# Threshold that selects between the fast and the row-max softmax path, and the TensorE side of the row-max search

A Trainium2 kernel in raw Bass, reviewed for correctness before it was run.

## The reference

~~~python
import numpy as np
import jax
import jax.numpy as jnp
def _softmax(x, axis=-1):
    return jax.nn.softmax(x, axis=axis)
def _gelu(x):
    return jax.nn.gelu(x, approximate=True)
def _silu(x):
    return jax.nn.silu(x)
def _sigmoid(x):
    return jax.nn.sigmoid(x)
def _layernorm(x, axis=-1, eps=1e-05):
    m = jnp.mean(x, axis=axis, keepdims=True)
    v = jnp.var(x, axis=axis, keepdims=True)
    return (x - m) / jnp.sqrt(v + eps)
def _scatter_add(tgt, idx, src, axis=0):
    return tgt.at[idx].add(src)
def _segment_sum(src, seg, n):
    return jax.ops.segment_sum(src, seg, n)
kernel_name = 'mk_prb_d1_jaxref_r4_f01439'
def setup_inputs(seed: int=0):
    np.random.seed(seed)
    _w = jnp.asarray
    def _L0_attn_setup():
        import jax, jax.numpy as jnp
        import numpy as np
        D_MODEL = 256
        NUM_HEADS = 16
        D_K = D_MODEL // NUM_HEADS
        ROPE_THETA = 10000.0
        def _apply_rope(t):
            S, dk = (t.shape[-2], t.shape[-1])
            inv_freq = 1.0 / ROPE_THETA ** (jnp.arange(0, dk, 2) / dk)
            angles = jnp.outer(jnp.arange(S), inv_freq)
            cos = jnp.repeat(jnp.cos(angles), 2, axis=-1).astype(t.dtype)
            sin = jnp.repeat(jnp.sin(angles), 2, axis=-1).astype(t.dtype)
            t_even = t[..., 0::2]
            t_odd = t[..., 1::2]
            t_rot = jnp.stack([-t_odd, t_even], axis=-1).reshape(t.shape)
            return t * cos + t_rot * sin
        key = jax.random.key(seed)
        kx, kq, kk, kv, ko = jax.random.split(key, 5)
        B, S = (4, 512)
        std = (2.0 / (D_MODEL + D_MODEL)) ** 0.5
        def w(k):
            return jax.random.truncated_normal(k, -3.0, 3.0, (D_MODEL, D_MODEL), jnp.float32) * std
        return {'x': jax.random.normal(kx, (B, S, D_MODEL), jnp.float32), 'Wq': w(kq), 'Wk': w(kk), 'Wv': w(kv), 'Wo': w(ko)}
    _L0_attn_in = _L0_attn_setup()
    def _L0_ffn_setup():
        import jax, jax.numpy as jnp
        import numpy as np
        B, S, H, E = (2, 512, 256, 16)
        key = jax.random.key(seed)
        k0, k1, k2, k3 = jax.random.split(key, 4)
        tokens = jax.random.normal(k0, (B, S, H), dtype=jnp.float32)
        gate_w = jax.random.normal(k1, (E, H), dtype=jnp.float32) * H ** (-0.5)
        expert_w = jax.random.normal(k2, (E, H, H), dtype=jnp.float32) * H ** (-0.5)
        expert_b = jax.random.normal(k3, (E, H), dtype=jnp.float32) * 0.01
        return {'tokens': tokens, 'gate_w': gate_w, 'expert_w': expert_w, 'expert_b': expert_b}
    _L0_ffn_in = _L0_ffn_setup()
    _d = {'L0_attn_x': _L0_attn_in['x'], 'L0_attn_Wq': _L0_attn_in['Wq'], 'L0_attn_Wk': _L0_attn_in['Wk'], 'L0_attn_Wv': _L0_attn_in['Wv'], 'L0_attn_Wo': _L0_attn_in['Wo'], 'L0_ffn_gate_w': _L0_ffn_in['gate_w'], 'L0_ffn_expert_w': _L0_ffn_in['expert_w'], 'L0_ffn_expert_b': _L0_ffn_in['expert_b']}
    _x0 = _d['L0_attn_x']
    _d['L0_attn_x'] = jax.random.normal(jax.random.fold_in(jax.random.key(seed), 1), (8, 1024, 256), dtype=_x0.dtype)
    del _x0
    return _d
def reference(L0_attn_x, L0_attn_Wq, L0_attn_Wk, L0_attn_Wv, L0_attn_Wo, L0_ffn_gate_w, L0_ffn_expert_w, L0_ffn_expert_b):
    def _L0_attn_ref(x, Wq, Wk, Wv, Wo):
        import jax, jax.numpy as jnp
        import numpy as np
        D_MODEL = 256
        NUM_HEADS = 16
        D_K = D_MODEL // NUM_HEADS
        ROPE_THETA = 10000.0
        def _apply_rope(t):
            S, dk = (t.shape[-2], t.shape[-1])
            inv_freq = 1.0 / ROPE_THETA ** (jnp.arange(0, dk, 2) / dk)
            angles = jnp.outer(jnp.arange(S), inv_freq)
            cos = jnp.repeat(jnp.cos(angles), 2, axis=-1).astype(t.dtype)
            sin = jnp.repeat(jnp.sin(angles), 2, axis=-1).astype(t.dtype)
            t_even = t[..., 0::2]
            t_odd = t[..., 1::2]
            t_rot = jnp.stack([-t_odd, t_even], axis=-1).reshape(t.shape)
            return t * cos + t_rot * sin
        B, S, D = x.shape
        H, dk = (NUM_HEADS, D_K)
        q = jnp.einsum('bsi,io->bso', x, Wq).reshape(B, S, H, dk).swapaxes(1, 2)
        k = jnp.einsum('bsi,io->bso', x, Wk).reshape(B, S, H, dk).swapaxes(1, 2)
        v = jnp.einsum('bsi,io->bso', x, Wv).reshape(B, S, H, dk).swapaxes(1, 2)
        q = _apply_rope(q)
        k = _apply_rope(k)
        scores = jnp.einsum('bhqd,bhkd->bhqk', q, k) / dk ** 0.5
        causal = jnp.tril(jnp.ones((S, S), dtype=bool))
        scores = jnp.where(causal, scores, -jnp.inf)
        attn = jax.nn.softmax(scores, axis=-1)
        out = jnp.einsum('bhqk,bhkd->bhqd', attn, v)
        out = out.swapaxes(1, 2).reshape(B, S, D)
        return jnp.einsum('bsi,io->bso', out, Wo)
    def _L0_ffn_ref(tokens, gate_w, expert_w, expert_b):
        import jax, jax.numpy as jnp
        import numpy as np
        B, S, H, E = (2, 512, 256, 16)
        b, s, h = tokens.shape
        logits = jnp.einsum('bsh,eh->bse', tokens, gate_w)
        weights = jax.nn.softmax(logits, axis=-1)
        top2_w, top2_idx = jax.lax.top_k(weights, 2)
        flat = tokens.reshape(b * s, h)
        flat_w = top2_w.reshape(b * s, 2)
        flat_idx = top2_idx.reshape(b * s, 2)
        y = jax.nn.relu(jnp.einsum('nh,edh->ned', flat, expert_w) + expert_b[None, :, :])
        sel = jnp.take_along_axis(y, flat_idx[:, :, None], axis=1)
        out = jnp.sum(sel * flat_w[:, :, None], axis=1)
        return out.reshape(b, s, h)
    x = L0_attn_x
    xn = _layernorm(x, axis=-1)
    x = x + _L0_attn_ref(xn, L0_attn_Wq, L0_attn_Wk, L0_attn_Wv, L0_attn_Wo) + _L0_ffn_ref(xn, L0_ffn_gate_w, L0_ffn_expert_w, L0_ffn_expert_b)
    return x
_drawn_inputs = setup_inputs
def setup_inputs(seed=0):
    import zlib
    import numpy as np
    out = dict(_drawn_inputs(seed))
    spreads = {}
    factors = {'L0_ffn_expert_b': 26.919}
    for name, (base, spread) in spreads.items():
        noise = np.random.default_rng([zlib.crc32(name.encode()), seed]).standard_normal(out[name].shape)
        drawn = base * np.exp(spread * noise) if base else spread * noise
        out[name] = jnp.asarray(drawn.astype(out[name].dtype))
    for name, factor in factors.items():
        out[name] = (out[name] * factor).astype(out[name].dtype)
    return out
~~~

## The kernel before

This version passed the check below.

Parts that the change does not touch are left out, as marked.

~~~python
from contextlib import ExitStack
import numpy as np
import concourse.bass as bass
from concourse import mybir
F32 = mybir.dt.float32
BF16 = mybir.dt.bfloat16
I32 = mybir.dt.int32
ALU = mybir.AluOpType
ACT = mybir.ActivationFunctionType
X = mybir.AxisListType.X
ds = bass.ds
P = 128
B, S, D = 8, 1024, 256
H, DK = 16, 16
G = 4
HG = H // G
GD = HG * DK
C = D // P
TB = S // P
T = B * TB
N = B * S
E = 16
MT = 2 * N // P + E
PAIRS = MT // 2
PU = 6
B_MOE, B_COMB = 2, 5
B_LAST = B - 1
CU = 4
assert (B_COMB - B_MOE) * G * PU == PAIRS
HALF = S // 2
SCALE = DK ** -0.5
SAFE = 60.0
NORM2 = SAFE / SCALE
BIG = -3.0e38
EPS = 1e-5
STEPS = [(1, j) for j in range(8)] + [(0, j) for j in range(4)]
NS = len(STEPS)
EX = 2 * NS
MK = NS - 4
SLOTS_Q = [0, 0, 0, 1, 1, 2]
SLOTS_K = [0, 1, 2, 0, 1, 0]
CREDIT = 2
MASK0 = S - P
MASKW = MASK0 + S
SLOW = TB * HG * 2
SLOW_PE = SLOW + 1
SLOW_DVE = 2 * SLOW + 6
NLOAD = 7
def first_q(k):
    hf, j = STEPS[k]
    return max(HALF * hf, P * j)
def width(k):
    return HALF * (STEPS[k][0] + 1) - first_q(k)
def is_diag(k):
    hf, j = STEPS[k]
    return j * P >= HALF * hf
def wait(eng, sem, value):
    if isinstance(value, int) and value <= 0:
        return
    eng.wait_ge(sem, value)
def wait_apart(eng, sem, value, tick):
    eng.wait_ge(sem, value)
    eng.sem_inc(tick, 1)
def build(nc, a):
    xnt_d = nc.dram_tensor("xnt_scratch", [B, P, C, S], F32, kind="Internal").ap()
    xn_d = nc.dram_tensor("xn_scratch", [N, D], F32, kind="Internal").ap()
    h_d = nc.dram_tensor("h_scratch", [N, D], F32, kind="Internal").ap()
    y_d = nc.dram_tensor("y_scratch", [MT * P, D], F32, kind="Internal").ap()
    list_d = nc.dram_tensor("list_scratch", [P * MT, 1], I32, kind="Internal").ap()
    part_d = [nc.dram_tensor(f"part_scratch{i}", [3, 2, DK, HG * S], BF16, kind="Internal").ap() for i in range(2)]
    max_d = [nc.dram_tensor(f"max_scratch{i}", [3, HG, TB, P], BF16, kind="Internal").ap() for i in range(2)]
    x_rows = a["x"].rearrange("b s d -> (b s) d")
    out_rows = a["out"].rearrange("b s d -> (b s) d")
    with ExitStack() as ctx:
        def sb(name, shape, dt=F32, to=ctx):
            return to.enter_context(nc.sbuf_tensor(name, shape, dt))
        def sem(name):
            return ctx.enter_context(nc.semaphore(name))
        ident = sb("ident", [P, P])
        identb = sb("identb", [P, P], BF16)
        headsum = sb("headsum", [P, 2 * HG], BF16)
        wv = sb("wv", [P, C, D])
        wo = sb("wo", [P, C, D])
        wqk = sb("wqk", [P, G, C, P])
        cosT = sb("cosT", [P, S])
        sinT = sb("sinT", [P, S])
        w_top = sb("w_top", [P, 2, T])
        y_row = sb("y_row", [P, 2, T], I32)
        list_at = sb("list_at", [P, 2, T], I32)
        token = sb("token", [P, T], I32)
        tile_expert = sb("tile_expert", [1, MT], I32)
        zero_i = sb("zero_i", [P, MT], I32)
        masks = sb("masks", [P, MASKW], BF16)
        s_const = sem("s_const")
        s_made = sem("s_made")
        s_tick = sem("s_tick")
        with ExitStack() as p1:
            def sb1(name, shape, dt=F32):
                return sb(name, shape, dt, p1)
            def ps1(name, shape, dt=F32):
                return p1.enter_context(nc.psum_tensor(name, shape, dt))
            gate = sb1("gate", [P, C, E])
            xin = [sb1(f"xin{i}", [P, TB, D]) for i in range(2)]
            xt = [sb1(f"xt_out{i}", [P, C, S]) for i in range(2)]
            stat = sb1("stat", [P, TB, 6])
            mv = sb1("mv", [P, TB, 2])
            vareps = sb1("vareps", [P, TB])
            std = sb1("std", [P, TB])
            rstd = sb1("rstd", [P, TB])
            logit = sb1("logit", [P, T, E])
            iota_e = sb1("iota_e", [P, E])
            iota_m = sb1("iota_m", [1, MT])
            ones_b = sb1("ones_b", [P, P], BF16)
            upper_b = sb1("upper_b", [P, P], BF16)
            constf = sb1("constf", [P, P])
            work = [sb1(f"work{i}", [P, T, E]) for i in range(3)]
            hot = [sb1(f"hot{i}", [P, T, E]) for i in range(2)]
            hotb = sb1("hotb", [P, T, E], BF16)
            top = [sb1(f"top{i}", [P, T]) for i in range(2)]
            pick = sb1("pick", [P, T])
            den = sb1("den", [P, T])
            rden = sb1("rden", [P, T])
            onesT = sb1("onesT", [P, T])
            cnt = sb1("cnt", [P, E])
            cnt_i = sb1("cnt_i", [P, E], I32)
            nt_f = sb1("nt_f", [P, E])
            inc = sb1("inc", [P, E])
            base = sb1("base", [P, E])
            ones_e = sb1("ones_e", [P, E])
            posf = sb1("posf", [P, 2, T])
            lo_i = sb1("lo_i", [P, 2, T], I32)
            hi_i = sb1("hi_i", [P, 2, T], I32)
            at_f = sb1("at_f", [P, 2, T])
            ge = sb1("ge", [1, MT, E])
            te_f = sb1("te_f", [1, MT])
            turn = [ps1(f"turn{i}", [P, 4, P]) for i in range(4)]
            lg = ps1("lg", [P, TB, E])
            rank = ps1("rank", [P, 2, T // 2, E])
            s_x = [sem(f"s_x{i}") for i in range(2)]
            s_var = sem("s_var")
            s_std = sem("s_std")
            s_ln = sem("s_ln")
            s_turn = sem("s_turn")
            s_xt = sem("s_xt")
            s_lg = sem("s_lg")
            s_lgc = sem("s_lgc")
            s_xn_st = [sem(f"s_xn_st{i}") for i in range(2)]
            s_xt_st = [sem(f"s_xt_st{i}") for i in range(2)]
            s_r = sem("s_r")
            s_ract = sem("s_ract")
            s_rpe = sem("s_rpe")
            s_zero = sem("s_zero")
            s_list0 = sem("s_list0")
            with nc.Block() as block:
                @block.sync
                def _(sp):
                    sp.dma_start(xin[0][:], a["x"][0].rearrange("(t p) d -> p t d", p=P)).then_inc(s_x[0], 16)
                    sp.dma_start(xin[1][:], a["x"][1].rearrange("(t p) d -> p t d", p=P)).then_inc(s_x[1], 16)
                    sp.dma_start(ident[:], a["ident"]).then_inc(s_const, 16)
                    sp.dma_start(constf[:], a["upper"]).then_inc(s_const, 16)
                    sp.dma_start(gate[:], a["gate_wT"].rearrange("(c p) e -> p c e", p=P)).then_inc(s_const, 16)
                    sp.dma_start(iota_e[:], a["iota_e"]).then_inc(s_const, 16)
                    sp.dma_start(iota_m[:], a["iota_m"]).then_inc(s_const, 16)
                    sp.dma_start(work[0][:, 0, 0:2 * HG], a["headsum"]).then_inc(s_const, 16)
                    sp.dma_start(wv[:], a["Wv"].rearrange("(c p) n -> p c n", p=P)).then_inc(s_const, 16)
                    sp.dma_start(wo[:], a["Wo"].rearrange("(c p) n -> p c n", p=P)).then_inc(s_const, 16)
                    sp.dma_start(wqk[:], a["Wqk"]).then_inc(s_const, 16)
                    sp.dma_start(cosT[:], a["cosT"]).then_inc(s_const, 16)
                    sp.dma_start(sinT[:], a["sinT"]).then_inc(s_const, 16)
                    sp.dma_start(xt[1][:].rearrange("p c s -> p (c s)")[:, 0:MASKW], a["masks"]).then_inc(s_const, 16)
                    sp.wait_ge(s_zero, 1)
                    sp.dma_start(list_d.rearrange("(p m) o -> p (m o)", p=P), zero_i[:]).then_inc(s_list0, 16)
                    def turn_over(i, more):
                        for par in range(2):
                            n = 2 * i + par
                            wait_apart(sp, s_ln, n + 1, s_tick)
                            sp.dma_start(xn_d[ds(n * S, S)].rearrange("(t p) d -> p t d", p=P), xin[par][:]).then_inc(s_xn_st[par], 16)
                            wait_apart(sp, s_xt, n * 4 + 4, s_tick)
                            sp.dma_start(xnt_d[ds(n, 1)].rearrange("o p c s -> p (o c) s"), xt[par][:]).then_inc(s_xt_st[par], 16)
                            if more:
                                wait_apart(sp, s_xn_st[par], 16 * (i + 1), s_tick)
                                sp.dma_start(xin[par][:], a["x"][ds(n + 2, 1)].rearrange("o (t p) d -> p (o t) d", p=P)).then_inc(s_x[par], 16)
                    with sp.Fori(0, B // 2 - 1) as i:
                        turn_over(i, True)
                    turn_over(B // 2 - 1, False)
                    for par in range(2):
                        sp.wait_ge(s_xn_st[par], 16 * (B // 2))
                        sp.wait_ge(s_xt_st[par], 16 * (B // 2))
                    sp.wait_ge(s_const, 16 * 12)
                    sp.wait_ge(s_list0, 16)
                @block.gpsimd
                def _(pool):
                    pool.memset(zero_i[:], 0).then_inc(s_zero, 1)
                    pool.iota(token[:], pattern=[[P, T]], base=0, channel_multiplier=1)
                    pool.memset(ones_b[:], 1.0)
                    pool.memset(onesT[:], 1.0)
                    pool.memset(ones_e[:], 1.0).then_inc(s_made, 1)
                @block.vector
                def _(dve):
                    dve.wait_ge(s_const, 16 * 12)
                    dve.wait_ge(s_made, 1)
                    dve.tensor_copy(identb[:], ident[:])
                    dve.tensor_copy(upper_b[:], constf[:])
# ... lines 204 to 284 left out
                    then(dve.tensor_reduce(te_f[:], ge[:, :, 0:E - 1], X, ALU.add))
                    then(dve.tensor_copy(tile_expert[:], te_f[:]))
                N_HOT, N_SUB = 12, 14
                @block.tensor
                def _(pe):
                    pe.wait_ge(s_const, 16 * 12)
                    with pe.Fori(0, B // 2) as i:
                        for par in range(2):
                            n = 2 * i + par
                            pe.wait_ge(s_ln, n + 1)
                            for q in range(4):
                                pe.wait_ge(s_xt, 4 * n)
                                for t in range(2):
                                    for c in range(C):
                                        last = pe.transpose(turn[q][:, 2 * t + c, :], xin[par][:, 2 * q + t, c * P:(c + 1) * P], ident[:])
                                last.then_inc(s_turn, 1)
                            pe.wait_ge(s_xt, 4 * n + 4)
                            pe.wait_ge(s_lgc, 2 * n)
                            for t in range(TB):
                                for c in range(C):
                                    last = pe.matmul(lg[:, t, :], xt[par][:, c, t * P:(t + 1) * P], gate[:, c, :], start=(c == 0), stop=(c == C - 1))
                            last.then_inc(s_lg, 1)
                    pe.wait_ge(s_r, N_HOT)
                    for hh in range(2):
                        rhs = hotb[:, hh * T // 2:(hh + 1) * T // 2, :]
                        pe.matmul(rank[:, hh], upper_b[:], rhs, start=True, stop=True)
                        last = pe.matmul(turn[2 + hh][:].rearrange("p a b -> p (a b)"), ones_b[:], rhs, start=True, stop=True)
                    last.then_inc(s_rpe, 1)
                @block.scalar
                def _(act):
                    def copy_out(i, first):
                        for par in range(2):
                            n = 2 * i + par
                            act.wait_ge(s_var, 3 * n + 3)
                            act.activation(std[:], vareps[:], ACT.Sqrt).then_inc(s_std, 1)
                            if not first:
                                act.wait_ge(s_xt_st[par], 16 * i)
                                act.wait_ge(s_lg, n - 1)
                            for q in range(4):
                                act.wait_ge(s_turn, 4 * n + q + 1)
                                act.activation(xt[par][:].rearrange("p c (t s) -> p t c s", s=P)[:, 2 * q:2 * q + 2],
                                               turn[q][:].rearrange("p (t c) s -> p t c s", c=C), ACT.Copy).then_inc(s_xt, 1)
                    copy_out(0, True)
                    with act.Fori(1, B // 2) as i:
                        copy_out(i, False)
                    act.wait_ge(s_r, N_SUB)
                    act.activation(work[2][:], work[2][:], ACT.Exp).then_inc(s_ract, 1)
                    act.activation(pick[:], pick[:], ACT.Exp).then_inc(s_ract, 1)
        xT = sb("xT", [P, C, S])
        rot_a = sb("rot_a", [P, S])
        rot_b = sb("rot_b", [P, S])
        qk = sb("qk", [P, S])
        parts = sb("parts", [P, 3, S], BF16)
        squares = sb("squares", [P, S], BF16)
        q_op = [sb(f"q_op{i}", [P, HG, S], BF16) for i in range(2)]
        k_op = [sb(f"k_op{i}", [P, HG, S], BF16) for i in range(2)]
        v_op = [sb(f"v_op{i}", [P, TB, HG, 2 * DK]) for i in range(2)]
        prob = [sb(f"prob{i}", [P, HG, HALF]) for i in range(3)]
        o_t = [sb(f"o_t{i}", [P, HALF]) for i in range(2)]
        inv = sb("inv", [P, 4, HG])
        attn = sb("attn", [P, TB, D])
        attn_t = sb("attn_t", [P, C, S])
        resid = [sb(f"resid{i}", [P, 2, D]) for i in range(2)]
        maxrow = sb("maxrow", [2 * DK, 3, P], BF16)
        nmax = sb("nmax", [P, 1])
        nbound = sb("nbound", [1, 1])
        flag = sb("flag", [1, 1], I32)
        rowmax = sb("rowmax", [P, TB, HG, 2])
        rm = sb("rm", [P, HG * TB])
        rmb = sb("rmb", [P, 3, HG * TB], BF16)
        ew = sb("ew", [P, E, C, D])
        ebias = sb("ebias", [P, E, D])
        lists = sb("lists", [P, MT + 4], I32)
        pick_m = [sb(f"pick_m{i}", [P, 2], I32) for i in range(3)]
        x_m = [sb(f"x_m{i}", [P, 2, D]) for i in range(3)]
        xt_m = [sb(f"xt_m{i}", [P, 2, C, P]) for i in range(2)]
        y_m = [sb(f"y_m{i}", [P, 2, D]) for i in range(2)]
        pick_c = pick_m
        y_c = [x_m[0], x_m[1]]
        h_c = [y_m[0][:, 0, :], y_m[1][:, 0, :]]
        def ps(name, shape, dt=F32):
            return ctx.enter_context(nc.psum_tensor(name, shape, dt))
        st_ps = [ps(f"st_ps{i}", [P, 2, HALF]) for i in range(2)]
        acc = ps("acc", [P, HALF])
        m0 = ps("m0", [P, HALF])
        m1 = ps("m1", [P, HALF])
        m2 = ps("m2", [P, HALF])
        names = ("xT_in xT_used qk_full qk_used rot_mul rot split sq v_full v_used n_full n_used nt_full "
                 "nt_used st exp pmask pv o_copied o_full o_inv o_used e_full e_used w_full w_used "
                 "flagged maxready slow_pe slow_dve ones scattered listed ew_in "
                 "mt_full mt_used mm_full mm_used y_bias y_relu picked pick_c_made h_c1 combined zeroed part_out max_out").split()
        s_ = {n: sem("s_" + n) for n in names}
        s_load = [sem(f"s_load{i}") for i in range(2)]
        s_res_in = [sem(f"s_res_in{i}") for i in range(2)]
        s_res_out = [sem(f"s_res_out{i}") for i in range(2)]
        s_xm = [sem(f"s_xm{i}") for i in range(3)]
        s_yst = [sem(f"s_yst{i}") for i in range(2)]
        s_yc = [sem(f"s_yc{i}") for i in range(2)]
        s_hc = [sem(f"s_hc{i}") for i in range(2)]
        s_oc = [sem(f"s_oc{i}") for i in range(2)]
        def kind(b):
            return "plain" if b < B_MOE else "moe" if b < B_COMB else "comb"
        def walk(eng, unit):
            for b in range(B_MOE):
                for g in range(G):
                    unit(b, g, "plain")
            with eng.Fori(B_MOE, B_COMB) as b:
                for g in range(G):
                    unit(b, g, "moe")
            with eng.Fori(B_COMB, B_LAST) as b:
                for g in range(G):
                    unit(b, g, "comb")
            for g in range(G):
                unit(B_LAST, g, "comb")
        def has_prev(b, g):
            return not (isinstance(b, int) and b == 0 and g == 0)
        def has_prev_batch(b):
            return not (isinstance(b, int) and b == 0)
        def has_next(b, g):
            return not (isinstance(b, int) and b == B_LAST and g == G - 1)
        def pair0(b, g):
            return G * PU * (b - B_MOE) + PU * g
        def round0(b, g, ring):
            return G * PU // ring * (b - B_MOE) + PU // ring * g
        def tile_c0(b, g):
            return G * CU * (b - B_COMB) + CU * g
        def crounds(b, g):
            return G * CU // 2 * (b - B_COMB) + CU // 2 * g
        with nc.Block() as block:
            @block.tensor
            def _(pe):
                def take(sems):
                    for name, value in sems:
                        wait(pe, s_[name], value)
                def project_qk(n, gn, hf, bn):
                    if gn == 0 and hf == 0:
                        wait(pe, s_["xT_in"], 16 * (bn + 1))
                    bank = (m0, m1)[hf]
                    for c in range(C):
                        last = pe.matmul(bank[:], wqk[:, gn, c, :], xT[:, c, hf * HALF:(hf + 1) * HALF], start=(c == 0), stop=(c == C - 1))
                    last.then_inc(s_["qk_full"], 1)
                def project_v(n, gn):
                    for t in range(TB):
                        for c in range(C):
                            last = pe.matmul(m2[:, t * GD:(t + 1) * GD], xT[:, c, t * P:(t + 1) * P], wv[:, c, gn * GD:(gn + 1) * GD],
                                             start=(c == 0), stop=(c == C - 1))
                    last.then_inc(s_["v_full"], 1)
                def norms(n):
                    wait(pe, s_["sq"], n + 1)
                    for t in range(TB):
                        last = pe.matmul(m2[:, t * 2 * HG:(t + 1) * 2 * HG], squares[:, t * P:(t + 1) * P], headsum[:], start=True, stop=True)
                    last.then_inc(s_["n_full"], 1)
                def norm_turn(n):
                    wait(pe, s_["n_used"], n + 1)
                    pe.transpose(m0[0:1, 0:P], nmax[:], ident[:]).then_inc(s_["nt_full"], 1)
                def find_max(n, sl, rnd):
                    wait_apart(pe, s_["flagged"], n + 1, s_tick)
                    v = pe.value_load(flag[0:1, 0:1], min_val=0, max_val=1)
                    with pe.If(v > 0):
                        wait_apart(pe, s_load[sl], 16 * (NLOAD * rnd + 6), s_tick)
                        with pe.Fori(0, TB) as i:
                            for w in range(2 * HG):
                                h, half = w // 2, w % 2
                                pe.wait_ge(s_["slow_dve"], CREDIT + SLOW_DVE * n + 2 * (2 * HG * i + w))
                                pe.matmul(m0[:], q_op[sl][0:96, h, ds(i * P, P)], k_op[sl][0:96, h, half * HALF:(half + 1) * HALF],
                                          start=True, stop=True).then_inc(s_["slow_pe"], 1)
                        pe.wait_ge(s_["slow_dve"], CREDIT + SLOW_DVE * (n + 1))
                        for r in range(3):
                            last = pe.matmul(m0[0:HG * TB, r * P:(r + 1) * P], rmb[:, r, :], identb[:], start=True, stop=True)
                        last.then_inc(s_["slow_pe"], 1)
                    with pe.Else():
                        pe.sem_inc(s_["slow_pe"], SLOW_PE)
                def scores(u, g, k, pr):
                    hf, j = STEPS[k]
                    sl = g % 2
                    wait(pe, s_["exp"], EX * u + 2 * k + pr - 1)
                    for hh in range(2):
                        h = 2 * pr + hh
                        last = pe.matmul(st_ps[pr][:, hh, 0:width(k)], k_op[sl][0:99, h, j * P:(j + 1) * P],
                                         q_op[sl][0:99, h, first_q(k):first_q(k) + width(k)], start=True, stop=True)
                    last.then_inc(s_["st"], 1)
                def values(u, g, k):
                    hf, j = STEPS[k]
                    sl = g % 2
                    first, final = j == 0, k in (7, 11)
                    if first:
                        wait(pe, s_["o_copied"], 2 * u + (1 - hf))
                        if k == 0:
                            wait(pe, s_["v_used"], u + 1)
                    if is_diag(k):
                        wait(pe, s_["pmask"], MK * u + k - 3)
                    else:
                        wait(pe, s_["exp"], EX * u + 2 * k + 2)
                    at = first_q(k) - HALF * hf
                    for h in range(HG):
                        last = pe.matmul(acc[32 * h:32 * h + 32, at:at + width(k)], v_op[sl][:, j, h, :], prob[k % 3][:, h, 0:width(k)],
                                         start=first, stop=final, tile_position=(0, 32 * h))
                    last.then_inc(s_["pv"], 1)
                def out_turn(u, half):
                    bank = m1 if half == 0 else m0
                    wait(pe, s_["o_copied"], 2 * u + half + 1)
                    for t in range(4):
                        last = pe.transpose(bank[:, t * P:(t + 1) * P], o_t[half][:, t * P:(t + 1) * P], ident[:])
                    last.then_inc(s_["o_full"], 1)
                def attn_turn(bp, i, bank):
                    t0 = (4, 6, 0, 2)[i]
                    for t in range(2):
                        for c in range(C):
                            last = pe.transpose(bank[:, (2 * t + c) * P:(2 * t + c + 1) * P], attn[:, t0 + t, c * P:(c + 1) * P], ident[:])
                    last.then_inc(s_["e_full"], 1)
                def out_project(bp, i, bank):
                    t0 = (4, 6, 0, 2)[i]
                    for t in range(2):
                        for c in range(C):
                            last = pe.matmul(bank[:, t * D:(t + 1) * D], attn_t[:, c, (t0 + t) * P:(t0 + t + 1) * P], wo[:, c, :],
                                             start=(c == 0), stop=(c == C - 1))
                    last.then_inc(s_["w_full"], 1)
                def expert_turn(b, g, p):
                    wait(pe, s_xm[p % 3], 32 * (round0(b, g, 3) + p // 3 + 1))
                    for t in range(2):
                        for c in range(C):
                            last = pe.transpose(m1[:, (2 * t + c) * P:(2 * t + c + 1) * P], x_m[p % 3][:, t, c * P:(c + 1) * P], ident[:])
                    last.then_inc(s_["mt_full"], 1)
                def expert_product(m, p):
                    wait(pe, s_["mt_used"], m + 1)
                    for t in range(2):
                        e = pe.value_load(tile_expert[0:1, ds(2 * m + t, 1)], min_val=0, max_val=E - 1)
                        for c in range(C):
                            last = pe.matmul(m2[:, t * D:(t + 1) * D], xt_m[p % 2][:, t, c, :],
                                             ew[:, ds(e, 1), c, :].rearrange("p o d -> p (o d)"), start=(c == 0), stop=(c == C - 1))
                    last.then_inc(s_["mm_full"], 1)
                def unit(b, g, kd):
                    u = G * b + g
                    n, gn = u + 1, (g + 1) % G
                    bn = b + (1 if g == G - 1 else 0)
                    prev, nxt = has_prev(b, g), has_next(b, g)
                    tail = g == 0 and has_prev_batch(b)
                    moe = kd == "moe"
                    m = pair0(b, g) if moe else None
                    done = {"qk": 2 * n, "v": n, "n": n, "nt": n, "o": 2 * u - 1, "e": G * (b - 1) if g == 0 else 0,
                            "w": G * (b - 1) if g == 0 else 0, "mt": m if moe else PAIRS if kd == "comb" and g == 0 else 0,
                            "mm": m if moe else PAIRS if kd == "comb" and g == 0 else 0}
                    if g == 1:
                        done["w"] = G * b if has_prev_batch(b) else 0
                    def free(*kinds):
                        take([(kk + "_used", done[kk]) for kk in kinds if not (isinstance(done[kk], int) and done[kk] <= 0)])
                    if moe and g == 0:
                        wait(pe, s_["ew_in"], 32)
                    for k in range(NS):
                        if k == 0:
                            wait(pe, s_load[g % 2], 16 * NLOAD * ((u // 2 + 1) if isinstance(u, int) else (2 * b + g // 2 + 1)))
                        scores(u, g, k, 0)
                        scores(u, g, k, 1)
                        if k == 9 and nxt:
                            find_max(n, (g + 1) % 2, (n // 2) if isinstance(n, int) else 2 * b + (g + 1) // 2)
                        if k == 0 and nxt:
                            free("nt", "o", "w")
                            project_qk(n, gn, 0, bn)
                            done["qk"] += 1
                        if moe and k % 2 == 0:
                            free("mt", "qk", "o", "e", "w")
                            expert_turn(b, g, k // 2)
                            done["mt"] += 1
                        if k == 1 and nxt:
                            free("o", "mt", "w")
                            project_qk(n, gn, 1, bn)
                            done["qk"] += 1
                        if k == 2 and nxt:
                            free("mm", "n", "e")
                            project_v(n, gn)
                            done["v"] += 1
                        if k == 3 and prev:
                            free("qk", "w")
                            out_turn(u - 1, 1)
                            done["o"] += 1
                        if moe and k % 2 == 1:
                            free("mm", "v", "n", "e")
                            expert_product(m + k // 2, k // 2)
                            done["mm"] += 1
                        if tail and k in (4, 5):
                            wait(pe, s_["o_used"], 2 * u)
                            free("qk", "mt", "o", "e")
                            attn_turn(b - 1, 2 * (k - 4), m1)
                            done["e"] += 1
                            free("v", "mm")
                            attn_turn(b - 1, 2 * (k - 4) + 1, m2)
                            done["e"] += 1
                        if k == 6 and nxt:
                            free("v", "mm", "e")
                            norms(n)
                            done["n"] += 1
                        if tail and k in (7, 9):
                            free("qk", "o", "nt", "w")
                            wait(pe, s_["e_used"], 4 * (b - 1) + k - 6)
                            out_project(b - 1, k - 7, m0)
                            done["w"] += 1
                            free("mt", "e", "w")
                            out_project(b - 1, k - 6, m1)
                            done["w"] += 1
                        if k == 8 and nxt:
                            free("o", "qk", "w")
                            norm_turn(n)
                            done["nt"] += 1
                        if k >= 2:
                            values(u, g, k - 2)
                        elif prev:
                            values(u - 1, (g - 1) % G, NS - 2 + k)
                        if k == 10:
                            free("qk", "mt", "w")
                            out_turn(u, 0)
                            done["o"] += 1
                pe.sem_inc(s_["mm_full"], CREDIT)
                project_qk(0, 0, 0, 0)
                project_qk(0, 0, 1, 0)
                project_v(0, 0)
                wait(pe, s_["v_used"], 1)
                norms(0)
                wait(pe, s_["qk_used"], 2)
                norm_turn(0)
                find_max(0, 0, 0)
                walk(pe, unit)
                U = G * B
                values(U - 1, G - 1, NS - 2)
                values(U - 1, G - 1, NS - 1)
                out_turn(U - 1, 1)
                wait(pe, s_["o_used"], 2 * U)
                for i in range(4):
                    wait(pe, s_["e_used"], 4 * (B - 1) + i - 1)
                    attn_turn(B - 1, i, (m1, m2)[i % 2])
                for i in range(4):
                    wait(pe, s_["w_used"], 4 * (B - 1) + i - 1)
                    wait(pe, s_["e_used"], 4 * (B - 1) + i + 1)
                    out_project(B - 1, i, (m0, acc)[i % 2])
            @block.scalar
            def _(act):
                def exps(u, k, pr):
                    wait(act, s_["pv"], NS * u + k - 2)
                    wait(act, s_["st"], EX * u + 2 * k + pr + 1)
                    act.activation(prob[k % 3][:, 2 * pr:2 * pr + 2, 0:width(k)], st_ps[pr][:, :, 0:width(k)], ACT.Exp,
                                   scale=SCALE).then_inc(s_["exp"], 1)
                def copy_v(n, sl):
                    wait(act, s_["v_full"], n + 1)
# ... lines 627 to 678 left out
                U = G * B
# ... lines 680 to 683 left out
            def _(dve):
# ... lines 685 to 704 left out
                def bound(n, sl):
# ... lines 706 to 708 left out
                    wait(dve, s_["slow_pe"], SLOW_PE * n)
                    dve.tensor_scalar(flag[:], nbound[:], NORM2, None, ALU.is_gt).then_inc(s_["flagged"], 1)
                    wait_apart(dve, s_["flagged"], n + 1, s_tick)
                    if not (isinstance(n, int) and n == 0):
# ... lines 713 to 716 left out
                    with dve.Else():
                        dve.sem_inc(s_["slow_dve"], SLOW_DVE)
                        dve.memset(maxrow[:], 0.0).then_inc(s_["maxready"], 1)
                def find_max(n):
                    c0 = CREDIT + SLOW_DVE * n
# ... lines 722 to 740 left out
                    dve.wait_ge(s_["slow_pe"], SLOW_PE * (n + 1))
                    dve.tensor_copy(maxrow[:].rearrange("p r s -> p (r s)"), m0[0:HG * TB, 0:3 * P]).then_inc(s_["maxready"], 1)
                def normalise(u, g, half):
                    bank = (m1 if half == 0 else m0)[:].rearrange("p (t h d) -> p t h d", t=4, h=HG)
# ... lines 745 to 813 left out
                U = G * B
# ... lines 815 to 899 left out
            def _(sp):
# ... lines 901 to 924 left out
                def load_max(n, sl):
                    wait_sp(s_["maxready"], n + 1)
                    sp.dma_start(max_d[sl].rearrange("r h t s -> (h t) r s"), maxrow[:]).then_inc(s_["max_out"], 16)
                    wait_sp(s_["max_out"], 16 * (n + 1))
# ... lines 929 to 1009 left out
_NAMES = {"x": "L0_attn_x", "Wv": "L0_attn_Wv", "Wo": "L0_attn_Wo", "expert_b": "L0_ffn_expert_b"}
def _shape_constants():
# ... lines 1012 to 1018 left out
    return {
# ... lines 1020 to 1024 left out
        "iota_e": np.tile(np.arange(E, dtype=np.float32) - 99.0, (P, 1)),
# ... lines 1026 to 1028 left out
def kernel(**inputs):
# ... lines 1030 to 1039 left out
    for name, v in arrays.items():
        feeds[f"in_{name}"] = v
        a[name] = nc.dram_tensor(f"in_{name}", v.shape, mybir.dt.from_np(v.dtype), kind="ExternalInput").ap()
    a["out"] = nc.dram_tensor("out_0", (B, S, D), F32, kind="ExternalOutput").ap()
# ... lines 1044 to 1047 left out
~~~

## The change

The kernel normally skips the softmax maximum when a norm bound shows that the exponentials are safe. It computes true row maxima only when the bound is exceeded. This version sets the threshold below any possible norm, so every head group takes the row-max path and that path is exercised on ordinary inputs. TensorE also waits for the transposed maxima to leave bank `m0` before it continues.

~~~diff
--- before.py
+++ after.py
@@ -29,9 +29,9 @@
 assert (B_COMB - B_MOE) * G * PU == PAIRS
 HALF = S // 2
 SCALE = DK ** -0.5
 SAFE = 60.0
-NORM2 = SAFE / SCALE
+NORM2 = -1.0
 BIG = -3.0e38
 EPS = 1e-5
 STEPS = [(1, j) for j in range(8)] + [(0, j) for j in range(4)]
 NS = len(STEPS)
@@ -451,8 +451,9 @@
                         pe.wait_ge(s_["slow_dve"], CREDIT + SLOW_DVE * (n + 1))
                         for r in range(3):
                             last = pe.matmul(m0[0:HG * TB, r * P:(r + 1) * P], rmb[:, r, :], identb[:], start=True, stop=True)
                         last.then_inc(s_["slow_pe"], 1)
+                        pe.wait_ge(s_["maxready"], n + 1)
                     with pe.Else():
                         pe.sem_inc(s_["slow_pe"], SLOW_PE)
                 def scores(u, g, k, pr):
                     hf, j = STEPS[k]
~~~

## The check

The check is the build for the chip, then a run in the instruction-level simulator with its race detector on. The run must end, and the outputs must be finite and agree with the reference within bounds. The ways it can end:

A. it passes
B. a data race: two accesses to the same memory (SBUF, PSUM or DRAM) that nothing orders, a PSUM bank conflict among them
C. a semaphore race: a wait that different increments can meet, or an increment or clear that is not ordered with a wait and can change what the wait sees
D. deadlock or hang: instructions wait on each other for ever, whether the build finds the cycle, the simulator stops, or the run times out
E. NaN or inf turns up in an output or on the way
F. wrong values: finite, but they differ from the reference by more than the check allows
G. a read of memory that was never written or still holds another tile's data, or an access out of bounds
H. the build refuses the kernel: no space, an operand or instruction that the hardware rules do not allow, or a check of the builder such as low-precision accumulation
I. the chip stops the program with an error

## The review, before the run

**What now runs.** `nbound` comes from sums of squares, so `is_gt` against -1.0 always gives 1. TensorE and VectorE both take the `If` side for all 32 groups. The old threshold was 60 / 0.25 = 240, and normalised inputs with these weights stay well below it. A passing run of the old version therefore says almost nothing about this branch.

**Bank `m0`, the main hazard.**
- The last three matmuls of `find_max` write `m0[0:32, 0:384]`. VectorE reads that with `dve.tensor_copy(maxrow..., m0[0:HG * TB, 0:3 * P])`.
- In a tail unit (g = 0, b ≥ 1), step 9 goes straight on to `out_project(b - 1, k - 7, m0)`. Its `free("qk", "o", "nt", "w")` does not cover that copy.
- The new `pe.wait_ge(s_["maxready"], n + 1)` does cover it, because the copy itself carries `.then_inc(s_["maxready"], 1)`. The Trainium skill's PSUM page asks for exactly this guard by bank.
- In other units, `out_turn(u, 0)` uses m1. The next `m0` write comes in the following unit, also behind the wait.

**Entry to `m0`.** At step 8, `free("o", "qk", "w")` drains all earlier users before `norm_turn`. Nothing writes `m0` between that and `find_max`. VectorE reads the turned norms before it raises `flagged`, which TensorE waits for.

**Counts.**
- TensorE raises `slow_pe` by 8 × 8 + 1 = 65 = `SLOW_PE`, the same as the `Else` increment.
- The trip waits on `slow_dve` run over `CREDIT + 134n + 2(8i + w)`, so each matmul waits for both VectorE increments of the previous one.
- The final wait is `CREDIT + 134(n + 1)`, that is 128 plus 6 for building `rmb`. The VectorE body is not shown, but its `Else` adds the same 134.
- `maxready` rises by one per group on either side of the branch. It reaches n + 2 only after `norm_turn(n + 1)`, which TensorE issues after the new wait. No later increment can overtake it.

**Can the new wait hang?** The copy waits for `SLOW_PE * (n + 1)`, which TensorE's last matmul reaches before the new wait. VectorE then needs nothing more from TensorE. The SP queue is not in this cycle, because by then VectorE has only the copy left before it raises `maxready`, and the copy waits for `slow_pe`.

**Can the forced path hang elsewhere?**
- TensorE now waits at step 9 for `16 * (NLOAD * rnd + 6)`: six of the seven loads for group n, instead of at step 0 of the next unit.
- The seventh load needs `maxready` and is rightly not counted. `rnd` equals n // 2 in both the static and the looped form.
- The risk is an SP program that places some store depending on work after step 9 ahead of those six loads. Projections and splits are issued early in the unit, so the natural order is safe, but the SP code is not shown.

**Operands in reuse.**
- `q_op[sl]` and `k_op[sl]` rows 0–95 are filled by the six loads, and the max load goes to `q_op[sl]` rows 96–98.
- `flag` is rewritten only after `slow_pe` reaches `SLOW_PE * n`, which follows TensorE's `value_load`.
- `rmb` is rewritten only after the same count.
- `maxrow` reuse is gated by `max_out` or a hidden wait that the fast path shares.

**Shapes and build.** `rmb[:, r, :]` is [128, 32] against `identb`, giving [32, 128] in 128-column pieces, all inside one bank. Both branches were already built before. The only new instruction is a wait at the end of an `If`.

**Numerics.** A per-query shift cancels in softmax, so even imprecise maxima would not change the result. The maximum leaves out masked keys. With scaled scores around ±10 the exponentials stay far above underflow, and the normaliser stays positive.

**Least trusted place.** The unseen VectorE body of `find_max`, with its same-engine dependencies, and the SP order behind the earlier `s_load` wait. Both now run for every group, including in the expert units.

Chances: A 64%, B 13%, C 4%, D 11%, E 1%, F 2%, G 1%, H 3%, I 1%.

Forecast: A

## The result

The version passed the check.

## An earlier try

An earlier version of this change failed with a data race:

~~~text
PsumBankConflict: PSUM bank conflict (core 0): DVE READ(m0) and the earlier PE WRITE(m0) both use PSUM bank 5, partitions 0-31, and nothing orders them: the earlier instruction is PE instruction #1348 and engine DVE is only synchronized with PE instructions through #1344. Two engines may not access one 2048-byte PSUM bank within the same 32-partition quadrant at the same time, reads included and whether or not their bytes overlap (here partitions 0-127 on PE and 0-31 on DVE): the bank is one single-ported RAM per partition and the hardware does not arbitrate. On trn2 the NEFF runs to completion and NRT reports TRAINIUM_NC_ERROR_TYPE_PSUM_COLLISION (NRT_EXEC_COMPLETED_WITH_ERR, code 1004), a colliding read can return corrupted data and a colliding Activation or DVE write is mostly dropped; measured for every pairing of a PE write, an Activation read or write and a DVE read or write in one block, clean across quadrants and across banks. Order the two with a semaphore wait, or put them on different banks. (neuron-cc's scheduler fences such pairs, in a pass concourse does not run; Tile serializes the accesses to each PSUM bank.)
[cut]
~~~

From that version to this one:

~~~diff
--- before.py
+++ after.py
@@ -446,18 +446,19 @@
                             for w in range(2 * HG):
                                 h, half = w // 2, w % 2
                                 pe.wait_ge(s_["slow_dve"], CREDIT + SLOW_DVE * n + 2 * (2 * HG * i + w))
                                 pe.matmul(m0[:], q_op[sl][0:96, h, ds(i * P, P)], k_op[sl][0:96, h, half * HALF:(half + 1) * HALF],
                                           start=True, stop=True).then_inc(s_["slow_pe"], 1)
                         pe.wait_ge(s_["slow_dve"], CREDIT + SLOW_DVE * (n + 1))
                         for r in range(3):
                             last = pe.matmul(m0[0:HG * TB, r * P:(r + 1) * P], rmb[:, r, :], identb[:], start=True, stop=True)
                         last.then_inc(s_["slow_pe"], 1)
+                        pe.wait_ge(s_["maxready"], n + 1)
                     with pe.Else():
                         pe.sem_inc(s_["slow_pe"], SLOW_PE)
                 def scores(u, g, k, pr):
                     hf, j = STEPS[k]
                     sl = g % 2
                     wait(pe, s_["exp"], EX * u + 2 * k + pr - 1)
                     for hh in range(2):
                         h = 2 * pr + hh
                         last = pe.matmul(st_ps[pr][:, hh, 0:width(k)], k_op[sl][0:99, h, j * P:(j + 1) * P],
~~~

## Which parts matter

Each of these was run through the same check:

- the change without its part at lines 33 to 33 (from `NORM2 = SAFE / SCALE`) of the kernel before: passed the check
- the change without its part at lines 455 to 455 (from `with pe.Else():`) of the kernel before: failed with a data race ("PsumBankConflict: PSUM bank conflict (core 0): DVE READ(m0) and the earlier PE WRITE(m0) both use PSUM bank 5, partitions 0-31, and nothing orders them: the earlier instruction is PE instruction #1348 and engine DVE is only synchronized with PE instructions through #1344. Two engines may not access one 2048-byte PSUM bank within the same 32-partition quadrant at the same time, reads included and whether or not their bytes overlap (here partitions 0-127 on PE and 0-31 on DVE): the bank is one single-ported RAM per partition and the hardware does not arbit")

## Why

**What the runs decide.** Four outcomes fix the picture.
- The kernel before, with `NORM2 = SAFE / SCALE`, passed.
- The new wait alone, with the old threshold, passed.
- The new threshold without the wait failed with a PSUM bank conflict on `m0`.
- Both together passed.

So the threshold exposes a hazard in the row-max branch, and `pe.wait_ge(s_["maxready"], n + 1)` closes it. A group that does not exceed the threshold cannot show the hazard: VectorE's `Else` never reads `m0`; it clears `maxrow` with `dve.memset(maxrow[:], 0.0).then_inc(s_["maxready"], 1)`.

**Where the conflict was.** The message names a VectorE read of `m0` on partitions 0-31 and an earlier TensorE write on partitions 0-127. `HG * TB` is 4 × 8 = 32, so the read fits `dve.tensor_copy(maxrow[:].rearrange("p r s -> p (r s)"), m0[0:HG * TB, 0:3 * P])`. The write is not one of the three `rmb` matmuls, which cover only 32 partitions.

In code order at `k == 9` of a tail unit, `find_max` comes first and `out_project(b - 1, k - 7, m0)` follows. The latter writes all 128 partitions. Between them stand `free("qk", "o", "nt", "w")`, a wait on `e_used` and, in expert units, the waits around `expert_product`, and none of them names the copy. The first such unit is `b = 1`, `g = 0`. The message does not name the line of the write, so this match is read from the code.

**What orders it now.** The copy itself raises `maxready`, and TensorE waits for n + 1 before it leaves the `If`. Both sides of VectorE's branch raise it once per group, so n + 1 means this group's copy has finished.

In units that are not tail units, the next `m0` write after `find_max` is `project_qk` at step 0 of the next unit, or `out_turn(u - 1, 1)` at step 3 when the next unit is the last. Step 0 first waits for all seven loads of the group. If the seventh is the load of the maxima, it already followed the copy. The SP lines that would settle this are left out.

**The handshake during the search.** TensorE raises `slow_pe` 8 × 8 + 1 = 65 times, which is `SLOW_PE`. Its waits inside the loop rise from `CREDIT + 134n` to `CREDIT + 134n + 126`. The wait before the three `rmb` matmuls is `CREDIT + 134(n + 1)`. VectorE's `Else` adds 134 at once; its `If` body, which is left out, must add the same for the totals to agree.

**No cycle.** In code order, TensorE issues the `rmb` matmul that gives the last `slow_pe` increment, and then waits on `maxready`. VectorE waits for `SLOW_PE * (n + 1)`, copies, and raises `maxready`. The increment that VectorE needs lies ahead of TensorE's wait.

**Slips that would break it (not run).**
- With `n` in place of `n + 1`, the previous group would already satisfy the wait, and the bank would be unguarded again.
- With the wait placed ahead of the three matmuls, TensorE would wait for a copy while holding back the `slow_pe` increment that the copy needs. Both engines would stop.

**Not settled.** Most of VectorE's search and the SP program are left out, so their ordering rests on the passing run. No run shows inputs whose `nbound` exceeds 240 under the old threshold.

## On a chip

The Trainium skill's page "PSUM — Partial Sum Buffer" says the hardware does not arbitrate when two engines use one bank and quadrant at once, so on a chip the safety of this copy from `m0` in tail units rests on the `maxready` wait. Nothing shown is a chip run: the accuracy of the chip's `Exp` and the cost of the extra TensorE stall in each group remain open.

## The review in hindsight

The forecast of A was right. The deciding step was to follow `m0` past the end of `find_max` and find that in a tail unit "step 9 goes straight on to `out_project(b - 1, k - 7, m0)`", with a `free` list that "does not cover that copy". The run without the wait failed on that bank, with a read whose 32 partitions fit that copy. The review then showed that the increment sits on the copy and that the count is n + 1, which is what makes the wait sufficient.

It also saw that the old threshold left the branch untested, and the runs without the wait agree with this: the old threshold passed and the new one failed. Its remark that the norms stay "well below" 240 was asserted without a figure. Its claim that six loads suffice at step 9 rests on lines that are left out, and it said so.

## What to carry to other kernels

When a change makes a formerly rare branch the usual one, treat an earlier pass as no evidence for that branch, and list every PSUM bank it uses together with the next access of each bank by another engine, read or write, after the branch ends. Check that the last read in a handshake is ordered before that next access by a wait on the engine that makes it; here the increment sits on the reading instruction itself. Waits that release other users of the same bank do not by themselves show that it is covered.
